# A change to a kernel

A Trainium2 kernel in Tile. Each change is traced through the code before it is run; then its result is given, and at the end why.

## The inputs

From the reference program:

~~~python
kernel_name = 'mk_prb_d1_jaxref_r4_2f3741'
_drawn_inputs = setup_inputs
def setup_inputs(seed: int=0):
    np.random.seed(seed)
    _w = jnp.asarray
    def _L0_attn_setup():
        import jax, jax.numpy as jnp
        import numpy as np
        B, N, C, H = (8, 1024, 256, 16)
        D = C // H
        EPS = 1e-12
        def _l2norm(x):
            n = jnp.sqrt(jnp.sum(x * x, axis=-1, keepdims=True))
            return x / jnp.maximum(n, EPS)
        key = jax.random.key(seed)
        ks = jax.random.split(key, 5)
        return {'x': jax.random.normal(ks[0], (B, N, C), dtype=jnp.float32), 'qkv_w': jax.random.normal(ks[1], (C, 3 * C), dtype=jnp.float32) * 0.02, 'qkv_b': jax.random.normal(ks[2], (3 * C,), dtype=jnp.float32) * 0.02, 'proj_w': jax.random.normal(ks[3], (C, C), dtype=jnp.float32) * 0.02, 'proj_b': jax.random.normal(ks[4], (C,), dtype=jnp.float32) * 0.02}
    _L0_attn_in = _L0_attn_setup()
    def _L0_ffn_setup():
        import jax, jax.numpy as jnp
        import numpy as np
        HIDDEN = 256
        INTER = 1024
        key = jax.random.key(seed)
        k1, k2, k3, k4, k5 = jax.random.split(key, 5)
        hidden_states = jax.random.normal(k1, (4, 512, HIDDEN), dtype=jnp.float32)
        W1 = jax.random.normal(k2, (HIDDEN, INTER), dtype=jnp.float32) * (1.0 / np.sqrt(HIDDEN))
        b1 = jax.random.normal(k3, (INTER,), dtype=jnp.float32) * 0.02
        W2 = jax.random.normal(k4, (INTER, HIDDEN), dtype=jnp.float32) * (1.0 / np.sqrt(INTER))
        b2 = jax.random.normal(k5, (HIDDEN,), dtype=jnp.float32) * 0.02
        return {'hidden_states': hidden_states, 'W1': W1, 'b1': b1, 'W2': W2, 'b2': b2}
    _L0_ffn_in = _L0_ffn_setup()
    _d = {'L0_attn_x': _L0_attn_in['x'], 'L0_attn_qkv_w': _L0_attn_in['qkv_w'], 'L0_attn_qkv_b': _L0_attn_in['qkv_b'], 'L0_attn_proj_w': _L0_attn_in['proj_w'], 'L0_attn_proj_b': _L0_attn_in['proj_b'], 'L0_ffn_W1': _L0_ffn_in['W1'], 'L0_ffn_b1': _L0_ffn_in['b1'], 'L0_ffn_W2': _L0_ffn_in['W2'], 'L0_ffn_b2': _L0_ffn_in['b2']}
    _x0 = _d['L0_attn_x']
    _d['L0_attn_x'] = jax.random.normal(jax.random.fold_in(jax.random.key(seed), 1), (8, 1024, 256), dtype=_x0.dtype)
    del _x0
    return _d
def setup_inputs(seed=0):
    import zlib
    import numpy as np
    out = dict(_drawn_inputs(seed))
    spreads = {}
    factors = {'L0_attn_proj_b': 6.418, 'L0_ffn_b1': 8.0, 'L0_ffn_b2': 6.418}
    for name, (base, spread) in spreads.items():
        noise = np.random.default_rng([zlib.crc32(name.encode()), seed]).standard_normal(out[name].shape)
        drawn = base * np.exp(spread * noise) if base else spread * noise
        out[name] = jnp.asarray(drawn.astype(out[name].dtype))
    for name, factor in factors.items():
        out[name] = (out[name] * factor).astype(out[name].dtype)
    return out
~~~

## The kernel

This version passes the check below.

~~~python
from contextlib import ExitStack
import concourse.bass as bass
import concourse.tile as tile
from concourse import mybir
from concourse.bass import ts
from concourse.masks import make_identity
from concourse._compat import with_exitstack
F32 = mybir.dt.float32
AF = mybir.ActivationFunctionType
ALU = mybir.AluOpType
AX = mybir.AxisListType
@with_exitstack
def kernel_body(
    ctx: ExitStack,
    tc: tile.TileContext,
    x: bass.AP,
    qkv_w: bass.AP,
    qkv_b: bass.AP,
    proj_w: bass.AP,
    proj_b: bass.AP,
    w1: bass.AP,
    b1: bass.AP,
    w2: bass.AP,
    b2: bass.AP,
    out: bass.AP,
):
    nc = tc.nc
    P = 128
    B, N, C = x.shape
    H, D = 16, 16
    assert H * D == C
    INTER = w1.shape[1]
    NT = N // P
    HT = NT // 2
    HN = N // 2
    KC = C // P
    FC = INTER // P
    G = P // D
    S = 32
    R = P // S
    NP, HP = NT // 2, HT // 2
    LN_EPS = 1e-5
    L2_EPS = 1e-12
    const = ctx.enter_context(tc.tile_pool(name="const", bufs=1))
    big = ctx.enter_context(tc.tile_pool(name="big", bufs=2))
    one = ctx.enter_context(tc.tile_pool(name="one", bufs=1))
    work = ctx.enter_context(tc.tile_pool(name="work", bufs=2))
    small = ctx.enter_context(tc.tile_pool(name="small", bufs=4))
    psum = ctx.enter_context(tc.tile_pool(name="psum", bufs=7, space=bass.MemoryType.PSUM))
    ps_mix = ctx.enter_context(tc.tile_pool(name="ps_mix", bufs=1, space=bass.MemoryType.PSUM))
    CJ = C // R
    def rows_v(v, b, n):
        return v[b].rearrange("(n p t) c -> n p t c", n=2, p=P)[n]
    def squares_v(v, b, n, j):
        return v[b].rearrange("(n s r t) (j c) -> n j s r t c", n=2, s=S, r=R, j=R)[n, j]
    def bank(shape, name):
        return psum.tile(shape, F32, tag="bank", name=name)
    xs, xqs, xns, xnTs, xSs, hTs, qks, qTs, mixes, Ms, hSs = ({} for _ in range(11))
    def load(b, halves=(0, 1), pieces=1):
        if b not in xs:
            xs[b] = one.tile([P, NT, C], F32, tag="x", name=f"x_{b}")
        gt = HT // pieces
        for n in halves:
            for g in range(pieces):
                nc.sync.dma_start(
                    out=xs[b][:, n * HT + g * gt : n * HT + (g + 1) * gt, :],
                    in_=rows_v(x, b, n)[:, ts(g, gt), :],
                )
    def load_squares(b):
        xqs[b] = one.tile([P, 2, R, HT, CJ], F32, tag="xq", name=f"xq_{b}")
        for n in range(2):
            for j in range(R):
                nc.sync.dma_start(out=xqs[b][ts(j, S), n], in_=squares_v(x, b, n, j))
    ctx.enter_context(tc.manual_schedule())
    wqkv_sb = const.tile([P, KC, 3 * C], F32, tag="wqkv", name="wqkv_sb")
    qkvb_sb = const.tile([P, 3 * C], F32, tag="qkvb", name="qkvb_sb")
    def load_wqkv(cols):
        for k in range(KC):
            nc.sync.dma_start(out=wqkv_sb[:, k, cols], in_=qkv_w[ts(k, P), cols])
    def load_qkvb(cols):
        nc.sync.dma_start(out=qkvb_sb[:, cols], in_=qkv_b[cols].partition_broadcast(P))
    of_qk, of_v = slice(0, 2 * C), slice(2 * C, 3 * C)
    load(0, (0,), 2)
    load_wqkv(of_qk)
    load(0, (1,), 2)
    load_qkvb(of_qk)
    b1_rows = one.tile([FC, P], F32, tag="gT", name="b1_rows")
    nc.sync.dma_start(out=b1_rows, in_=b1.rearrange("(k p) -> k p", p=P))
    w1_sb = const.tile([P, KC, INTER], F32, tag="w1", name="w1_sb")
    for k in range(KC):
        nc.sync.dma_start(out=w1_sb[:, k, :], in_=w1[ts(k, P), :])
    load_wqkv(of_v)
    load_qkvb(of_v)
    projw_sb = const.tile([P, KC, C], F32, tag="projw", name="projw_sb")
    w2_sb = const.tile([P, FC, C], F32, tag="w2", name="w2_sb")
    ob = const.tile([P, 3, 2], F32, tag="ob", name="ob")
    def load_halves(dst, w):
        src = w.rearrange("(k p) (j m c) -> m j p k c", p=P, m=2, c=S)
        for m in range(2):
            for j in range(R):
                nc.sync.dma_start(out=dst[:, :, (m * R + j) * S : (m * R + j + 1) * S], in_=src[m, j])
    def load_rest():
        load_halves(projw_sb, proj_w)
        load_halves(w2_sb, w2)
        for i, v in enumerate((proj_b, b2)):
            for j in range(R):
                nc.sync.dma_start(
                    out=ob[ts(j, S), i, :],
                    in_=v.rearrange("(j m c) -> j c m", m=2, c=S)[j],
                )
    ident = const.tile([P, P], F32, tag="ident", name="ident")
    make_identity(nc, ident)
    eps_sb = const.tile([P, 1], F32, tag="eps", name="eps_sb")
    nc.vector.memset(eps_sb, LN_EPS)
    blk = const.tile([P, G], F32, tag="blk", name="blk")
    nc.vector.tensor_reduce(blk, ident.rearrange("p (g d) -> p g d", d=D), AX.X, ALU.add)
    def sums_of_b(eng, blocks, t):
        b11, b12, b21, b22 = blocks
        for dst, p, q in (
            (t[0], b12, b11), (t[1], b22, t[0]), (b12, b22, b12), (t[2], b21, t[1]),
        ):
            eng.tensor_tensor(dst, p, q, ALU.subtract)
    def sums_of_a(eng, blocks, s1, s2, s4, s3=True):
        a11, a12, a21, a22 = blocks
        eng.tensor_tensor(s1, a21, a22, ALU.add)
        eng.tensor_tensor(s2, s1, a11, ALU.subtract)
        eng.tensor_tensor(s4, a12, s2, ALU.subtract)
        if s3:
            eng.tensor_tensor(a21, a11, a21, ALU.subtract)
    HM, FH, HC = INTER // 2, FC // 2, C // 2
    w1t = const.tile([P, 3, HM], F32, tag="w1t", name="w1t")
    w2t = const.tile([P, 3, FH, HC], F32, tag="w2t", name="w2t")
    def sums_of_w1():
        sums_of_b(
            nc.gpsimd, [w1_sb[:, k, ts(m, HM)] for k in range(2) for m in range(2)],
            [w1t[:, i, :] for i in range(3)],
        )
    def sums_of_w2():
        sums_of_b(
            nc.gpsimd, [w2_sb[:, ts(k, FH), ts(m, HC)] for k in range(2) for m in range(2)],
            [w2t[:, i, :, :] for i in range(3)],
        )
        nc.gpsimd.tensor_tensor(ob[:, 2, :], ob[:, 0, :], ob[:, 1, :], ALU.add)
    def halves(tt):
        return [tt[:, k, ts(n, HP), :, :] for n in range(2) for k in range(2)]
    def sums_of_x(b):
        xSs[b] = one.tile([P, 3, HP, P, 2], F32, tag="xS", name=f"xS_{b}")
        sums_of_a(nc.gpsimd, halves(xnTs[b]), *(xSs[b][:, i] for i in range(3)), s3=False)
    def s3_of_x(b):
        a11, a12, a21, a22 = halves(xnTs[b])
        nc.gpsimd.tensor_tensor(a21, a11, a21, ALU.subtract)
    stats = {}
    def norm_stats(b, tiles):
        xt, n = xs[b], len(tiles)
        st = work.tile([P, NT, 6], F32, tag="st", name=f"st_{b}_{tiles[0]}")[:, :n, :]
        mv = small.tile([P, NT, 2], F32, tag="mv", name=f"mv_{b}_{tiles[0]}")[:, :n, :]
        for i, t in enumerate(tiles):
            nc.vector.bn_stats(st[:, i, :], xt[:, t, :])
        for i in range(n):
            nc.vector.bn_aggr(mv[:, i, :], st[:, i, :])
        rstd = small.tile([P, NT], F32, tag="rstd", name=f"rstd_{b}_{tiles[0]}")[:, :n]
        nc.scalar.activation(rstd, mv[:, :, 1], AF.Sqrt, bias=eps_sb)
        for i, t in enumerate(tiles):
            stats[b, t] = i, mv, rstd
    def norm_scale(b, tiles, on_act):
        i, mv, rstd = stats[b, tiles[0]]
        nc.vector.reciprocal(rstd, rstd)
        if on_act:
            nmr = small.tile([P, NT], F32, tag="nmr", name=f"nmr_{b}_{i}")[:, : len(tiles)]
            nc.vector.scalar_tensor_tensor(nmr, mv[:, :, 0], -1.0, rstd, ALU.mult, ALU.mult)
            for t in tiles:
                stats[b, t] += (nmr,)
    def norm_apply(b, tiles):
        if b not in xns:
            xns[b] = one.tile([P, NT, C], F32, tag="xn", name=f"xn_{b}")
        for t in tiles:
            xt, xn = xs[b][:, t, :], xns[b][:, t, :]
            i, mv, rstd, *nmr = stats.pop((b, t))
            if nmr:
                nc.scalar.activation(
                    xn, xt, AF.Identity, bias=nmr[0][:, i : i + 1], scale=rstd[:, i : i + 1]
                )
            else:
                nc.vector.tensor_scalar(
                    xn, xt, mv[:, i, 0:1], rstd[:, i : i + 1], ALU.subtract, ALU.mult
                )
    def turn_on_pe(dst, src, name, halves=(0, 1)):
        for h in halves:
            for kc in range(KC):
                tp = bank([P, HT, P], f"tp{name}_{h}_{kc}")
                for i in range(HT):
                    nc.tensor.transpose(tp[:, i, :], src[:, h * HT + i, ts(kc, P)], ident)
                nc.scalar.copy(
                    dst[:, kc, ts(h, HP), :, :].rearrange("p u m w -> p u w m"),
                    tp.rearrange("p (u w) m -> p u w m", w=2),
                )
    def turn(dst, src, name):
        sq = one.tile([P, R, KC, NP, S, 2], F32, tag="turn", name=f"turn_{name}")
        src = src[:, :, 0:C].rearrange("p (u w) (k j s) -> p j k u w s", w=2, k=KC, s=S)
        for j in range(R):
            nc.vector.transpose(sq[:, j, :, :, :, :].rearrange("p k u s w -> p k u w s"), src[:, j])
            for r in range(R):
                nc.sync.dma_start(
                    out=dst[ts(j, S), :, :, ts(r, S), :], in_=sq[ts(r, S), j, :, :, :, :]
                )
            yield
    turns = {}
    def turn_x(b):
        if b not in xnTs:
            xnTs[b] = big.tile([P, KC, NP, P, 2], F32, tag="xnT", name=f"xnT_{b}")
            turns["x", b] = turn(xnTs[b], xns[b], f"x_{b}")
        next(turns["x", b])
    def project(b, halves=(0, 1), with_k=True):
        xnT = xnTs[b]
        if b not in qks:
            qks[b] = one.tile([P, NT, 2 * C], F32, tag="qk", name=f"qk_{b}")
        qk = qks[b]
        late = []
        def norms(h, ss):
            nc.vector.tensor_scalar_max(ss, ss, L2_EPS * L2_EPS)
            nc.scalar.activation(ss, ss, AF.Sqrt)
            nc.vector.reciprocal(ss, ss)
            if with_k:
                scale(nc.gpsimd, b, h, 1)
        for h in halves:
            ss = work.tile([P, HT, 2 * H], F32, tag="ss", name=f"ss_{b}_{h}")
            norms_of[b, h] = ss
            for i in range(HT):
                t = h * HT + i
                pq = bank([P, 512], f"pq_{b}_{t}")
                for kc in range(KC):
                    nc.tensor.matmul(
                        pq, xnT[:, kc, t // 2, :, t % 2], wqkv_sb[:, kc, 0 : 2 * C],
                        start=(kc == 0), stop=(kc == KC - 1),
                    )
                nc.vector.tensor_tensor(qk[:, t, :], pq, qkvb_sb[:, 0 : 2 * C], ALU.add)
                sq = one.tile([P, 2 * C], F32, tag="sq", name=f"sq_{b}_{t}")
                nc.scalar.activation(sq, qk[:, t, :], AF.Square)
                while late:
                    late.pop(0)()
                late.append(lambda ss=ss, sq=sq, i=i: nc.vector.tensor_reduce(
                    ss[:, i, :], sq.rearrange("p (g d) -> p g d", d=D), AX.X, ALU.add
                ))
                if i == HT - 1:
                    late.append(lambda h=h, ss=ss: norms(h, ss))
        while late:
            late.pop(0)()
    norms_of = {}
    def scale(eng, b, h, s):
        part = qks[b][:, ts(h, HT), ts(s, C)].rearrange("p t (g d) -> p t g d", d=D)
        eng.tensor_tensor(
            part, part,
            norms_of[b, h][:, :, ts(s, H)].unsqueeze(3).to_broadcast([P, HT, H, D]), ALU.mult,
        )
    def scale_q(b, h):
        scale(nc.vector, b, h, 0)
    def turn_q(b):
        if b not in qTs:
            qTs[b] = one.tile([P, KC, NP, P, 2], F32, tag="qT", name=f"qT_{b}")
            turns["q", b] = turn(qTs[b], qks[b], f"q_{b}")
        next(turns["q", b])
    def sum_of_k(b):
        qk = qks[b]
        ksum = one.tile([P, 2, C], F32, tag="ksum", name=f"ksum_{b}")
        nc.gpsimd.tensor_tensor(ksum, qk[:, 0:2, C : 2 * C], qk[:, 2:4, C : 2 * C], ALU.add)
        nc.gpsimd.tensor_tensor(ksum, ksum, qk[:, 4:6, C : 2 * C], ALU.add)
        nc.gpsimd.tensor_tensor(ksum, ksum, qk[:, 6:8, C : 2 * C], ALU.add)
        nc.gpsimd.tensor_tensor(ksum[:, 0], ksum[:, 0], ksum[:, 1], ALU.add)
        mixes[b] = [ksum]
    def mix_g(b):
        qk, xn = qks[b], xns[b]
        gp = ps_mix.tile([P, KC, C], F32, tag="mix", name=f"gp_{b}")
        for f in range(KC):
            for t in range(NT):
                nc.tensor.matmul(
                    gp[:, f, :], xn[:, t, ts(f, P)], qk[:, t, C : 2 * C],
                    start=(t == 0), stop=(t == NT - 1),
                )
        gT = one.tile([P, KC, C], F32, tag="gT", name=f"gT_{b}")
        nc.scalar.copy(gT, gp)
        mixes[b].append(gT)
    def mix_kv(b):
        ksum, gT = mixes.pop(b)
        kvp = ps_mix.tile([P, KC, P], F32, tag="mix", name=f"kvp_{b}")
        for c in range(KC):
            cols = slice(2 * C + c * P, 2 * C + (c + 1) * P)
            nc.tensor.matmul(
                kvp[:, c, :], qkvb_sb[:, cols], ksum[:, 0, ts(c, P)], start=True, stop=False
            )
            for f in range(KC):
                nc.tensor.matmul(
                    kvp[:, c, :], wqkv_sb[:, f, cols], gT[:, f, ts(c, P)],
                    start=False, stop=(f == KC - 1),
                )
        kvm = one.tile([P, KC, P], F32, tag="Mt", name=f"kvm_{b}")
        for c in range(KC):
            nc.vector.tensor_tensor(
                kvm[:, c, :].rearrange("p (g d) -> p g d", d=D),
                kvp[:, c, :].rearrange("p (g d) -> p g d", d=D),
                blk.unsqueeze(2).to_broadcast([P, G, D]), ALU.mult,
            )
        mixes[b] = kvm
    def mix_m(b):
        kvm = mixes.pop(b)
        mp = ps_mix.tile([P, KC, C], F32, tag="mix", name=f"mp_{b}")
        for c in range(KC):
            nc.tensor.matmul(mp[:, c, :], kvm[:, c, :], projw_sb[:, c, :], start=True, stop=True)
        M = one.tile([P, KC, C], F32, tag="M", name=f"M_{b}")
        Mt = one.tile([P, 3, HC], F32, tag="Mt", name=f"Mt_{b}")
        Ms[b] = M, Mt
        nc.vector.tensor_copy(M, mp)
        sums_of_b(
            nc.vector, [M[:, k, ts(m, HC)] for k in range(2) for m in range(2)],
            [Mt[:, i, :] for i in range(3)],
        )
    def hidden(b):
        xnT, xS = xnTs[b], xSs[b]
        hT = one.tile([P, FC, NP, P, 2], F32, tag="hT", name=f"hT_{b}")
        hTs[b] = hT
        a11, a12, s3, a22 = halves(xnT)
        s1, s2, s4 = (xS[:, i] for i in range(3))
        hSs[b] = hS = one.tile([P, 3, FH + 1, HP, P, 2], F32, tag="hS", name=f"hS_{b}")
        def mm(dst, lhsT, rhs, start, stop):
            nc.tensor.matmul(dst, lhsT, rhs, start=start, stop=stop, skip_group_check=True)
        def block(i, n, m):
            return hT[:, i + m * FH, ts(n, HP), :, :]
        def relu(i, n, m, src):
            fc = i + m * FH
            nc.scalar.activation(
                block(i, n, m), src, AF.Relu, bias=b1_sb[:, fc : fc + 1]
            )
        def add(dst, p, q):
            nc.vector.tensor_tensor(dst, p, q, ALU.add)
            return dst
        def tmp(name):
            pool = work if name[:2] == "u2" else one
            return pool.tile([P, HP, P, 2], F32, tag=name[:2], name=f"{name}_{b}")
        held = {}
        def first(i):
            a, c_, d = (bank([P, HP, P, 2], f"ph{s}_{b}_{i}") for s in "acd")
            lo = ts(i, P)
            mm(a, w1_sb[:, 0, lo], a11, True, False)
            u1 = tmp(f"u1_{i}")
            nc.scalar.copy(u1, a)
            mm(c_, w1t[:, 1, lo], s2, True, True)
            u2 = add(tmp(f"u2_{i}"), c_, u1)
            mm(d, w1_sb[:, 0, HM + i * P : HM + (i + 1) * P], s3, True, False)
            u3 = add(tmp(f"u3_{i}"), d, u2)
            held[i] = [a, d, u2, u3]
        def fifth(i):
            e = bank([P, HP, P, 2], f"phe_{b}_{i}")
            mm(e, w1t[:, 0, ts(i, P)], s1, True, False)
            relu(i, 1, 1, add(block(i, 1, 1), e, held[i].pop()))
            held[i].append(e)
        def last(i):
            a, d, u2, e = held.pop(i)
            lo = ts(i, P)
            mm(a, w1_sb[:, 1, lo], a12, False, True)
            relu(i, 0, 0, a)
            mm(d, w1t[:, 2, lo], a22, False, True)
            relu(i, 1, 0, add(block(i, 1, 0), d, u2))
            mm(e, w1_sb[:, 1, HM + i * P : HM + (i + 1) * P], s4, False, True)
            relu(i, 0, 1, add(block(i, 0, 1), e, u2))
            sums_of_a(
                nc.vector if b == B - 1 and i == FH - 1 else nc.gpsimd,
                [block(i, n, k) for n in range(2) for k in range(2)],
                *(hS[:, s, i] for s in range(3)),
            )
        small_steps = first_steps(b) if b == 0 else later_steps(b)
        steps = [lambda: first(0), lambda: fifth(0)]
        for i in range(FH):
            if i + 1 < FH:
                steps += [lambda i=i: first(i + 1)]
            steps += [lambda i=i: last(i)]
            if i + 1 < FH:
                steps += [lambda i=i: fifth(i + 1)]
        for n, step in enumerate(steps):
            step()
            for small in small_steps.get(n, ()):
                small()
    def first_steps(b):
        lo, hi = range(HT), range(HT, NT)
        return {
            0: [lambda: sum_of_k(b), lambda: norm_stats(b + 1, lo)],
            2: [lambda: norm_stats(b + 1, hi), lambda: norm_scale(b + 1, lo, True)],
            3: [lambda: mix_g(b), lambda: norm_scale(b + 1, hi, False)],
            4: [lambda: norm_apply(b + 1, lo)],
            5: [lambda: norm_apply(b + 1, hi), lambda: load(b + 2), lambda: load_squares(b)],
            6: [lambda: mix_kv(b)],
            7: [lambda: turn_x(b + 1), lambda: turn_x(b + 1)],
            8: [lambda: turn_x(b + 1), lambda: turn_x(b + 1), lambda: scale_q(b, 0)],
            9: [lambda: mix_m(b)],
            10: [lambda: scale_q(b, 1)],
        }
    def later_steps(b):
        return {
            1: [lambda: mix_kv(b)],
            2: [lambda: scale_q(b, 0)],
            3: [lambda: scale_q(b, 1)],
            4: [lambda: mix_m(b)],
            5: [lambda: turn_q(b)],
            6: [lambda: turn_q(b)],
            7: [lambda: turn_q(b)],
            8: [lambda: turn_q(b)],
            9: [lambda: sums_of_q(b)],
        }
    def sums_of_q(b):
        sums_of_a(
            nc.vector if b == B - 1 else nc.gpsimd,
            halves(qTs[b]), *(hSs[b][:, s, FH] for s in range(3)),
        )
    def product(dst, lhs, rhs, start, stop):
        for n, (l, r) in enumerate(zip(lhs, rhs)):
            nc.tensor.matmul(
                dst, l, r, start=start and n == 0, stop=stop and n == len(lhs) - 1,
                skip_group_check=True,
            )
    def second(b):
        xq, hT, hS, qT, (M, Mt) = xqs[b], hTs[b], hSs[b], qTs[b], Ms[b]
        a11, a12, s3, a22 = (
            [hT[:, i + k * FH, ts(n, HP), :, :] for i in range(FH)] + [qT[:, k, ts(n, HP), :, :]]
            for n in range(2) for k in range(2)
        )
        s1, s2, s4 = ([hS[:, s, i] for i in range(FH + 1)] for s in range(3))
        b11, t3, b21, b22 = (
            [w2_sb[:, i + k * FH, ts(m, HC)] for i in range(FH)] + [M[:, k, ts(m, HC)]]
            for k in range(2) for m in range(2)
        )
        t1, t2, t4 = ([w2t[:, s, i, :] for i in range(FH)] + [Mt[:, s, :]] for s in range(3))
        def tmp(name):
            pool = work if name in ("u2", "y", "yt") else one
            return pool.tile([P, HP, P, 2], F32, tag=name, name=f"{name}_o_{b}")
        def add(dst, p, q):
            nc.vector.tensor_tensor(dst, p, q, ALU.add)
            return dst
        def turn_back(n, m, y, eng):
            yt = tmp("yt").rearrange("p a b c -> p (a b c)").rearrange(
                "p (u w r c) -> p u w r c", w=2, r=R, c=S
            )
            nc.vector.transpose(
                yt.rearrange("p u w r c -> p u r w c"),
                y.rearrange("p u (s r) w -> p u r w s", r=R),
            )
            xh = xq[:, n, :, :, ts(m, S)].rearrange("p r t c -> p t r c")
            eng.tensor_tensor(xh, xh, yt.rearrange("p u w r c -> p (u w) r c"), ALU.add)
        def join(n, m, bank_, u, eng=nc.gpsimd):
            y = tmp("y")
            nc.vector.scalar_tensor_tensor(y, bank_, ob[:, 2, m : m + 1], u, ALU.add, ALU.add)
            turn_back(n, m, y, eng)
        def store(n):
            for j in range(R):
                queue = nc.scalar if b == B - 1 and n == 1 and j % 2 else nc.sync
                queue.dma_start(out=squares_v(out, b, n, j), in_=xq[ts(j, S), n])
        a, c_, d, e = (bank([P, HP, P, 2], f"po{s}_{b}") for s in "acde")
        product(a, b11, a11, True, False)
        u1 = tmp("u1")
        nc.scalar.copy(u1, a)
        product(c_, t2, s2, True, True)
        u2 = add(tmp("u2"), c_, u1)
        product(d, t3, s3, True, False)
        u3 = add(tmp("u3"), d, u2)
        product(e, t1, s1, True, False)
        join(1, 1, e, u3)
        yield
        product(a, b21, a12, False, True)
        y = tmp("y")
        nc.scalar.activation(y, a, AF.Identity, bias=ob[:, 2, 0:1])
        turn_back(0, 0, y, nc.gpsimd)
        product(e, b22, s4, False, True)
        join(0, 1, e, u2)
        store(0)
        product(d, t4, a22, False, True)
        join(1, 0, d, u2, nc.vector if b == B - 1 else nc.gpsimd)
        store(1)
        yield
    norm_stats(0, range(0, 2))
    norm_stats(0, range(2, 4))
    xnTs[0] = big.tile([P, KC, NP, P, 2], F32, tag="xnT", name="xnT_0")
    for g in (0, 2):
        norm_scale(0, range(g, g + 2), False)
        norm_apply(0, range(g, g + 2))
    turn_on_pe(xnTs[0], xns[0], "x_0", (0,))
    for g in (4, 6):
        norm_stats(0, range(g, g + 2))
    for g in (4, 6):
        norm_scale(0, range(g, g + 2), True)
        norm_apply(0, range(g, g + 2))
    sums_of_w1()
    project(0, (0,), False)
    turn_on_pe(xnTs[0], xns[0], "x_0", (1,))
    b1_ps = bank([P, FC], "b1_ps")
    nc.tensor.transpose(b1_ps, b1_rows, ident[:FC, :FC])
    b1_sb = const.tile([P, FC], F32, tag="b1", name="b1_sb")
    nc.vector.tensor_copy(b1_sb, b1_ps)
    sums_of_x(0)
    project(0, (1,), False)
    s3_of_x(0)
    for h in range(2):
        scale(nc.gpsimd, 0, h, 1)
    load(1)
    load_rest()
    for b in range(B):
        if b > 0:
            load_squares(b)
            if b + 2 < B:
                load(b + 2)
        hidden(b)
        if b == 0:
            qTs[0] = one.tile([P, KC, NP, P, 2], F32, tag="qT", name="qT_0")
            turn_on_pe(qTs[0], qks[0], "q_0")
            sums_of_w2()
            sums_of_q(0)
        if b + 1 < B:
            project(b + 1)
        out_parts = second(b)
        next(out_parts)
        if b + 1 < B:
            sums_of_x(b + 1)
            s3_of_x(b + 1)
            sum_of_k(b + 1)
        if b + 2 < B:
            norm_stats(b + 2, range(NT))
            norm_scale(b + 2, range(NT), True)
        if b + 1 < B:
            mix_g(b + 1)
        if b + 2 < B:
            norm_apply(b + 2, range(NT))
            for _ in range(R):
                turn_x(b + 2)
        next(out_parts)
_INS = [
    "L0_attn_x", "L0_attn_qkv_w", "L0_attn_qkv_b", "L0_attn_proj_w", "L0_attn_proj_b",
    "L0_ffn_W1", "L0_ffn_b1", "L0_ffn_W2", "L0_ffn_b2",
]
_OUTS = [((8, 1024, 256), "float32")]
def kernel(**inputs):
    import numpy as _np
    import concourse.bacc as _bacc
    import concourse.tile as _tile
    from concourse import mybir as _mybir
    from concourse.bass_utils import run_bass_kernel_spmd as _run
    nc = _bacc.Bacc("TRN2", target_bir_lowering=False, num_devices=1)
    arrays, args = {}, []
    for name in _INS:
        a = _np.ascontiguousarray(inputs[name])
        arrays[f"in_{name}_dram"] = a
        args.append(nc.dram_tensor(f"in_{name}_dram", a.shape, _mybir.dt.from_np(a.dtype), kind="ExternalInput").ap())
    for i, (shape, dtype) in enumerate(_OUTS):
        dt = _mybir.dt.from_np(_np.dtype(dtype))
        args.append(nc.dram_tensor(f"out_{i}_dram", shape, dt, kind="ExternalOutput").ap())
    with _tile.TileContext(nc) as tc:
        kernel_body(tc, *args)
    r = _run(nc, [arrays], core_ids=[0])
    got = tuple(r.results[0][f"out_{i}_dram"] for i in range(len(_OUTS)))
    return got[0]
~~~

## The check

Each version is built for the chip and then run in the instruction-level simulator with its race detector on. The run must end, and the outputs must be finite and agree with the reference within bounds. A version can fail by a data race, a semaphore race, a deadlock, NaN or inf, wrong values, a read of memory that it has not written, or a refusal by the build. The simulator fills memory that was never written with NaN and refuses most reads of bytes that still belong to an earlier tile. Tile gives a tile its slot at its first write; tiles of one tag take their slots in the order in which the code first writes them, while other ready work may be reordered; a deadlock over slots is found when the kernel is built. The race detector takes semaphore waits and drains, with what follows from them, as order. Queue order serves between TensorE's matmuls and transposes, except in the row-tile case below; on another engine it does not order a compute instruction's write after an earlier compute instruction's read, whatever the distance. It also counts as data races, when nothing orders them, two engines on one PSUM bank and 32-partition quadrant, reads included; two matmuls from different row tiles of one tiling mode into one bank and quadrant; and two Pool instructions in which different Q7 cores both read or both write the same 16 partitions, the cores being counted from each operand's start partition. A wait on an engine's compute instruction covers its earlier compute instructions. Most reads of SBUF or PSUM bytes last written under another tensor's name are refused, padding included.

## Change 1, to the kernel above

~~~diff
--- before.py
+++ after.py
@@ -215,7 +215,6 @@
         if b not in qks:
             qks[b] = one.tile([P, NT, 2 * C], F32, tag="qk", name=f"qk_{b}")
         qk = qks[b]
-        late = []
         def norms(h, ss):
             nc.vector.tensor_scalar_max(ss, ss, L2_EPS * L2_EPS)
             nc.scalar.activation(ss, ss, AF.Sqrt)
@@ -243,9 +242,9 @@
                 ))
                 if i == HT - 1:
                     late.append(lambda h=h, ss=ss: norms(h, ss))
-        while late:
+        while late and h == 1:
             late.pop(0)()
-    norms_of = {}
+    norms_of, late = {}, []
     def scale(eng, b, h, s):
         part = qks[b][:, ts(h, HT), ts(s, C)].rearrange("p t (g d) -> p t g d", d=D)
         eng.tensor_tensor(
@@ -310,7 +309,7 @@
         Ms[b] = M, Mt
         nc.vector.tensor_copy(M, mp)
         sums_of_b(
-            nc.vector, [M[:, k, ts(m, HC)] for k in range(2) for m in range(2)],
+            nc.gpsimd, [M[:, k, ts(m, HC)] for k in range(2) for m in range(2)],
             [Mt[:, i, :] for i in range(3)],
         )
     def hidden(b):
@@ -388,9 +387,9 @@
             5: [lambda: norm_apply(b + 1, hi), lambda: load(b + 2), lambda: load_squares(b)],
             6: [lambda: mix_kv(b)],
             7: [lambda: turn_x(b + 1), lambda: turn_x(b + 1)],
-            8: [lambda: turn_x(b + 1), lambda: turn_x(b + 1), lambda: scale_q(b, 0)],
+            8: [lambda: turn_x(b + 1), lambda: turn_x(b + 1)],
             9: [lambda: mix_m(b)],
-            10: [lambda: scale_q(b, 1)],
+            11: [lambda: scale_q(b, 0), lambda: scale_q(b, 1)],
         }
     def later_steps(b):
         return {
@@ -402,7 +401,7 @@
             6: [lambda: turn_q(b)],
             7: [lambda: turn_q(b)],
             8: [lambda: turn_q(b)],
-            9: [lambda: sums_of_q(b)],
+            11 if b == B - 1 else 9: [lambda: sums_of_q(b)],
         }
     def sums_of_q(b):
         sums_of_a(
@@ -506,12 +505,15 @@
                 load(b + 2)
         hidden(b)
         if b == 0:
+            sums_of_w2()
+        if b + 1 < B:
+            project(b + 1, (0,))
+        if b == 0:
             qTs[0] = one.tile([P, KC, NP, P, 2], F32, tag="qT", name="qT_0")
             turn_on_pe(qTs[0], qks[0], "q_0")
-            sums_of_w2()
             sums_of_q(0)
         if b + 1 < B:
-            project(b + 1)
+            project(b + 1, (1,))
         out_parts = second(b)
         next(out_parts)
         if b + 1 < B:
~~~

### Trace

1. The hunks in the diff's order.
 - `project`: the local `late = []` goes away.
 - Tail flush: it becomes `while late and h == 1`, and `late` is made once beside `norms_of`. It touches tags `sq` (one slot) and `ss` (two slots).
 - `mix_m`: the four subtractions into `Mt` and `M` move from VectorE to GpSimd, all in SBUF.
 - `first_steps`: both `scale_q(0, ·)` calls move to step 11, on `qk_0` and `ss`.
 - `later_steps`: `sums_of_q` moves from step 9 to step 11 for b = 7, on `qT` and `hS`.
 - Main loop: `project(b+1)` splits into halves (0,) and (1,). For b = 0 the first half now stands ahead of `turn_on_pe(qTs[0], qks[0], "q_0")`, and `sums_of_w2()` comes earlier. This touches tags `qk`, `bank` and `qT`.

2. Scope of `late`. `project` no longer assigns the name, so it is a free variable there, bound at `norms_of, late = {}, []` before the first call. The `h` in the flush test is the loop variable: 0 after `(0,)`, 1 after `(1,)`. The inner `norms(h, ss)` has its own parameter. Each leftover lambda keeps the `b` and `with_k` of its own call, so `norms(0)` for b = 0 still skips the K scaling. This closes on Python's scoping.

3. What stays in `late` between the halves? After half 0, i = 7, two entries remain: the reduce of `sq_b_7` and `norms(0, ss)`. In half 1 at t = 8 the code writes `sq_b_8` with Square, then pops both. `sq` has one slot, so Square of t = 8 waits for the reduce of `sq_b_7`, which is emitted after it. That reduce sits on VectorE behind the add of t = 8 and needs only `sq_b_7` and `ss`, so no ring forms from this alone. The two `ss` tiles of an image fit the two slots, with `ss_b_0` still in use when `ss_b_1` is written. At b = 0, `scale(nc.gpsimd, 0, h, 1)` for both halves follows the flush of `project(0, (1,), False)`, so the norms are written first.

4. GpSimd in `mix_m`. `M` and `Mt` are SBUF float32; only `tensor_copy(M, mp)` reads PSUM, and it remains on VectorE. The Trainium skill's GPSIMD page bars that engine from PSUM, and no PSUM operand reaches it here. The write-after-write and read dependencies between VectorE's copy and the subtractions pass through the tracked tile `M`, with the semaphores generated. The order inside `sums_of_b` is unchanged: t[0] first, then t[1] from t[0], then b12 in place, then t[2]. All the operands span partitions 0–127, so the cores work on their own partitions. Closed.

5. Does step 11 exist? FC = 8 and FH = 4. `steps` begins with two entries, trips i = 0, 1, 2 add three each, and i = 3 adds only `last(3)`: 2 + 9 + 1 = 12, indices 0 to 11. So key 11 runs after `last(3)`. For b = 7, `sums_of_q` then reads a `qT_7` whose four turns were issued at steps 5 to 8, and writes `hS[:, s, 4]` before `second(7)` reads it. For b = 0, `scale_q(0, 0)` and `scale_q(0, 1)` multiply the Q halves of `qk_0` ahead of `turn_on_pe`, so the values would still be scaled before the transpose. Closed.

6. Main loop at b = 0, the order as written after `hidden(0)`: `sums_of_w2()`, `project(1, (0,))`, `qTs[0]` created, `turn_on_pe(qTs[0], qks[0], "q_0")`, `sums_of_q(0)`, `project(1, (1,))`. `sums_of_w2` reads `w2_sb` and `ob`, loaded by `load_rest()` before the loop. That move closes.

7. Which buffer does `project(1, (0,))` write? `qks[b] = one.tile([P, NT, 2 * C], F32, tag="qk", name=f"qk_{b}")`, from pool `one` with `bufs=1`. So `qk_1` takes the only slot, that of `qk_0`, at its first write: `nc.vector.tensor_tensor(qk[:, t, :], pq, qkvb_sb[:, 0 : 2 * C], ALU.add)` with t = 0. A tile is released only after all its accessors. Are there accessors of `qk_0` still to come? Yes: `nc.tensor.transpose(tp[:, i, :], src[:, h * HT + i, ts(kc, P)], ident)` with `src = qks[0]`, 2 halves × 2 chunks × 4... HT = NT // 2 = 8 // 2.

8. Correction to step 3: N = 1024, NT = 8, HT = 4, so half 0 is t = 0 to 3, the leftover is the reduce of `sq_b_3`, and half 1 starts at t = 4. The argument there stands unchanged. `turn_on_pe` on `qk_0` makes 2 × 2 × 4 = 16 transposes into four `bank` tiles.

9. Can the transposes get ahead of the add that waits for them? `project(1, (0,))` allocates `pq_1_0` to `pq_1_3`, four of the seven `bank` slots, so three slots can be left for `tpq_0_0` onward. Matmuls for these four need only `xnT_1` and the weights, so PE can issue them without waiting for the add and go on to the transposes. On PE there is no blockage: tp tiles 0, 1, 2 take slots 4 to 6 once `hidden(0)`'s banks are free. The fourth, `tpq_1_1`, needs the slot of a `bank` tile that has been released. With slots recycled from whichever is free, `tpq_0_0` can be released after its evacuation copy.

10. Does that copy run? It is `nc.scalar.copy(dst..., tp...)`, on ScalarE. Ahead of it in code order on ScalarE stand the Squares of `project(1, (0,))`: `nc.scalar.activation(sq, qk[:, t, :], AF.Square)`, four of them, each reading `qk_1`. They wait for VectorE's add, which waits for the release of `qk_0`, which waits for all 16 transposes. The context runs under `tc.manual_schedule()`, so ScalarE's stream keeps the code's order, and its queue is strict FIFO. The copy of `tpq_0_0` therefore sits behind Square of t = 0.

11. The ring: the 16 transposes fill four `tp` tiles; with `pq_1_0..3` unreleased only three slots exist, so `tpq_1_1` waits for a copy; the copies wait behind Square(t = 0); Square waits for the add of t = 0; the add waits for `qk_0`'s release; the release waits for the transposes into `tpq_1_1`. Four plus four is eight banks against `bufs=7`. `ps_mix` holds the eighth PSUM bank under another tag and cannot help. If ready copies could pass the Squares, the ring would open, yet the manual schedule leaves the printed order.

12. Forecast. The other hunks close. The `qk` slot, single and still owed to the transposes of `qk_0`, meets seven banks asked to serve eight tiles at b = 0, before any output is stored. A deadlock over slots, found at build, is the expected first failure; the residual doubt is whether ScalarE work may be reordered.

Verdict before the run: it deadlocks (chance of passing: 9 in 100).

### Result

The version deadlocked.

~~~text
DeadlockException: Deadlock detected!
Tile qk_1_527 (needed by I-532, InstTensorTensor from kernel.py::235) is waiting for a slot of tag 'qk' of pool 'one' (bufs=1); all of that tag's slots are held by qk_0_176.
Tile tpq_0_1_1_575 (needed by I-576, InstMatmult from kernel.py::192) is waiting for a slot of tag 'bank' of pool 'psum' (bufs=7); all of that tag's slots are held by pq_1_0_529, pq_1_1_535, pq_1_2_542, pq_1_3_549, tpq_0_0_0_557, tpq_0_0_1_563, tpq_0_1_0_569.
If the tiles on a line above must be live at the same time, raise bufs= for their tag or give some of them another tag.
  line 553, in kernel: with _tile.TileContext(nc) as tc:
~~~

## Why change 1 failed

Another version passed the same check. Against the failing version:

~~~diff
--- before.py
+++ after.py
@@ -389,7 +389,7 @@
             7: [lambda: turn_x(b + 1), lambda: turn_x(b + 1)],
             8: [lambda: turn_x(b + 1), lambda: turn_x(b + 1)],
             9: [lambda: mix_m(b)],
-            11: [lambda: scale_q(b, 0), lambda: scale_q(b, 1)],
+            10: [lambda: scale_q(b, 0), lambda: scale_q(b, 1)],
         }
     def later_steps(b):
         return {
@@ -505,15 +505,12 @@
                 load(b + 2)
         hidden(b)
         if b == 0:
-            sums_of_w2()
-        if b + 1 < B:
-            project(b + 1, (0,))
-        if b == 0:
             qTs[0] = one.tile([P, KC, NP, P, 2], F32, tag="qT", name="qT_0")
             turn_on_pe(qTs[0], qks[0], "q_0")
+            sums_of_w2()
             sums_of_q(0)
         if b + 1 < B:
-            project(b + 1, (1,))
+            project(b + 1)
         out_parts = second(b)
         next(out_parts)
         if b + 1 < B:
~~~

The main loop now runs `project(b + 1, (0,))` before `turn_on_pe(qTs[0], qks[0], "q_0")`. Tag `qk` comes from pool `one`, opened with `bufs=1`, so `qk_1` can take its slot, at the add `nc.vector.tensor_tensor(qk[:, t, :], pq, ...)` (I-532), only after every accessor of `qk_0` is done. The transposes of `qk_0` are such accessors, and they are written later.

They need four `bank` tiles (two halves, two chunks). Four are already held by `pq_1_0` to `pq_1_3`, which only the blocked adds can empty. Three remain for `tpq_0_0_0`, `tpq_0_0_1` and `tpq_0_1_0`; the fourth, `tpq_0_1_1`, finds all seven held. The three are emptied by `nc.scalar.copy`, which likely stands behind the Squares that read `qk_1`; the message names the held slots but not that ScalarE link. That a tile gets its slot at its first write comes from the statement of the check; that `qk_0` still holds the `qk` slot comes from the message.

The repair's second hunk puts `turn_on_pe` before the whole `project(b + 1)`, so `qk_0` has its last accessor earlier in the code. That removes the cycle itself. The first hunk only keeps `scale_q` inside `hidden`, one step earlier.

On a chip. The build stops while the instructions are being ordered, so no program exists and nothing reaches a chip.

The trace in hindsight. The forecast was right, and by the real cause. Steps 7 to 11 decided it: one `qk` slot owed to `qk_0`, four `pq` tiles plus four `tp` tiles against `bufs=7`. The message confirms the eight tiles and both waits.

Step 3 is false at "After half 0, i = 7": HT is 4, so i = 3; step 8 corrected this, leaving `sq_b_3` and t = 4. Steps 9 to 11 also misname the transpose tiles: with name `q_0`, the format `tp{name}_{h}_{kc}` gives `tpq_0_0_0` for their `tpq_0_0` and `tpq_0_1_1` for their `tpq_1_1`; the count of four is right.

The doubt in step 12 about reordering is settled as to outcome, since the build did report the cycle. That the copies sit behind the Squares remains likely, as the message does not list them. The passing version still moves `mix_m`'s subtractions to GpSimd and keeps `late` shared, so those closures agree with a pass.

To carry over. When a call that first writes a new tile of a `bufs=1` tag is moved ahead of the last readers of the old tile, check whether those readers need slots, here PSUM banks, held by tiles that only the blocked write can release.
